# A change to a kernel

A Trainium2 kernel in Tile for eight cores. Each change is traced through the code before it is run; then its result is given, and at the end why.

## The inputs

From the reference program:

~~~python
kernel_name = 'mk_cond_resid_d4_seqx_r4_8c1319'
~~~

The reference program's inputs, by name, type and shape, before any split over the cores:

~~~text
x: bfloat16 [4, 512, 512]
fside_BxSx1_0: bfloat16 [4, 512, 1]
cond_2048: bfloat16 [4, 512]
L1_cond_W_emb: bfloat16 [512, 1024]
L1_cond_b_emb: bfloat16 [1024]
L1_cond_g_norm: bfloat16 [512]
L1_cond_W_qkv: bfloat16 [512, 1536]
L1_cond_g_q: bfloat16 [32]
L1_cond_g_k: bfloat16 [32]
L1_cond_W_out: bfloat16 [512, 512]
L2_cond_W_ih: bfloat16 [512, 1536]
L2_cond_W_hh: bfloat16 [512, 1536]
L2_cond_b_ih: bfloat16 [1536]
L2_cond_b_hh: bfloat16 [1536]
L3_cond_ada_w: bfloat16 [512, 3072]
L3_cond_ada_b: bfloat16 [3072]
L3_cond_qkv_w: bfloat16 [512, 6144]
L3_cond_qkv_b: bfloat16 [6144]
L3_cond_out_w: bfloat16 [2048, 512]
L3_cond_out_b: bfloat16 [512]
L3_cond_ffn_w1: bfloat16 [512, 2048]
L3_cond_ffn_b1: bfloat16 [2048]
L3_cond_ffn_w2: bfloat16 [2048, 512]
L3_cond_ffn_b2: bfloat16 [512]
~~~

## The kernel

This version passes the check below. Parts that the changes do not touch are left out, as marked.

~~~python
import numpy as np
import ml_dtypes
import concourse.bass as bass
import concourse.tile as tile
from concourse import mybir
from concourse.replica_groups import get_hbm_peer
from concourse.libnrt import PhysicalAddress, logical_to_physical_core_id
from concourse.kernels.custom_comms.operand import DstId, remote_transfer, get_peer_info
BF = mybir.dt.bfloat16
F32 = mybir.dt.float32
I32 = mybir.dt.int32
ALU = mybir.AluOpType
ACTF = mybir.ActivationFunctionType
AX = mybir.AxisListType
ds = bass.ds
KTOP = 5120
NIT = 7
def input_shard_spec():
    b = ("core_a", "core_b")
    return {
        "x": (b, None, None),
        "fside_BxSx1_0": (b, None, None),
        "cond_2048": (b, None),
        "L3_cond_out_w": ("hbm", None),
    }
def kernel(tc, ins, outs):
    nc = tc.nc
    out = outs[0]
    I = ins
    G = [list(range(8))]
    V, S, P, T, SP = nc.vector, nc.scalar, nc.gpsimd, nc.tensor, nc.sync
    mm = T.matmul
    pid = nc.partition_id()
    half = pid % 2
    with tc.sbuf_pool(name="sb", bufs=1) as sb, tc.psum_pool(name="psp", bufs=8) as psp, \
# ... lines 36 to 38 left out
        def st(shape, dt, name):
            return sb.tile(shape, dt, name=name)
        def ste(shape, dt, name):
            return ep.tile(shape, dt, name=name)
        def ps(dt=F32, n=512):
            return psp.tile([128, n], dt, name="ps", tag="ps")
# ... lines 45 to 47 left out
        with tc.collective(replica_groups=G, shared_outs=[c[:] for c in carr] + [xnO[:], yrc[:]],
                           sems=NIT + 3) as cc:
            def pair(sem, src, dst):
                for arm in tc.SwitchCoreId([mybir.EngineType.Pool], n=128):
                    hp = get_hbm_peer(arm.pa)
                    cc.remote_dma_fused([remote_transfer(
                        dst_ids=[DstId(rid=hp.peer_routing_id, pnc=hp.peer_pid)], dma_engine_mask=hp.peer_dma_mask,
                        remote_sem=sem.sem, src=src, dst=dst)])
                cc.wait_inc(sem, 16, acquire=[dst])
            eps = st([128, 1], F32, "eps")
            V.memset(eps[:], 1e-6)
            dumm = st([128, 2], F32, "dumm")
            S.activation(out=dumm[:, 0:1], in_=eps[:], func=ACTF.Exp)
            xt = ste([128, 4, 512], BF, "xt")
            vecA = ste([8, 128], BF, "vecA")
            vecB = ste([128, 128], BF, "vecB")
            own0, oth0 = half * 256, 256 - half * 256
            fs = I["fside_BxSx1_0"]
            SP.dma_start(out=xt[:, 0, :], in_=I["x"][0, ds(own0, 128), :])
            S.dma_start(out=vecA[0:2, :], in_=fs[0, ds(own0, 256), 0].rearrange("(a p) -> a p", p=128))
            SP.dma_start(out=xt[:, 1, :], in_=I["x"][0, ds(own0 + 128, 128), :])
            S.dma_start(out=vecA[2:4, :], in_=fs[0, ds(oth0, 256), 0].rearrange("(a p) -> a p", p=128))
            S.dma_start(out=vecA[4:8, :], in_=I["cond_2048"][0, :].rearrange("(a p) -> a p", p=128))
            for j in range(2):
                SP.dma_start(out=xt[:, 2 + j, :], in_=I["x"][0, ds(oth0 + j * 128, 128), :])
            identd = nc.inline_tensor(np.eye(128, dtype=np.float32), name="identf")
            identf = st([128, 128], F32, "identfs")
            S.dma_start(out=identf[:], in_=identd[:, :])
            condb = ste([128, 512], BF, "condb")
            SP.dma_start(out=condb[:], in_=I["cond_2048"][0:1, :].to_broadcast([128, 512]))
            probj = nc.inline_tensor(np.concatenate([
                2.0 ** (-3 - 0.5 * np.arange(2, 33)),
# ... lines 80 to 84 left out
            R = {"fs0": 0, "fs1": 2, "cond": 4}
            row = [0]
            def vrow(key, ap, n):
                SP.dma_start(out=vecB[row[0]:row[0] + n, :], in_=ap)
                R[key] = row[0] + 8
                row[0] += n
            def ldw(name, ap, kk, n, eng=SP, alloc=None):
                t = (alloc or ste)([128, kk, n], BF, name)
                eng.dma_start(out=t[:], in_=ap.rearrange("(k p) n -> p k n", p=128))
                return t
# ... lines 95 to 113 left out
            hfr = nc.inline_tensor(np.array([[0.0], [1.0]], np.float32), name="hfr")
            SP.dma_start(out=hf[:], in_=hfr[ds(half, 1), :].to_broadcast([128, 1]))
            w_out1 = ldw("w_out1", I["L1_cond_W_out"], 4, 512)
            w_ih = ldw("w_ih", I["L2_cond_W_ih"], 4, 1536, SP, st)
            w_hh = ldw("w_hh", I["L2_cond_W_hh"], 4, 1536, SP, st)
            ada_w = ldw("ada_w", I["L3_cond_ada_w"], 4, 3072, SP)
            onesf = st([128, 128], F32, "onesf")
            V.memset(onesf[:], 1.0)
            nhalfm = ste([128, 128], F32, "nhalfm")
            V.memset(nhalfm[:], -0.5)
            onesb = st([128, 128], BF, "onesb")
            V.memset(onesb[:], 1.0)
            onesn = st([128, 1], BF, "onesn")
            V.memset(onesn[:], 1.0 / 512)
            expo = st([128, 2], F32, "expo")
            V.memset(expo[:, 0:1], 0.637)
            V.memset(expo[:, 1:2], -0.5)
            def warm(src, m, n):
                p = ps()
                for _ in range(n):
                    mm(p[0:m, :], lhsT=src, rhs=w_qkv1[:, 0, 0:512], start=True, stop=True)
            vc = st([128, 136], F32, "vc")
            pv = ps(BF, 1024)
            T.transpose(pv[:, 0:8], vecA[:], ident[0:8, 0:8])
            V.tensor_copy(out=vc[:, 0:8], in_=pv[:, 0:8])
            def col(key, i=0, n=1):
                return vc[:, R[key] + i:R[key] + i + n]
            condT = st([128, 4], BF, "condT")
            V.tensor_copy(out=condT[:], in_=col("cond", 0, 4))
            rmax = ste([128, 4], F32, "rmax")
            e = ste([128, 4, 512], F32, "e")
# ... lines 145 to 148 left out
            for j in range(4):
                V.tensor_reduce(out=rmax[:, j:j + 1], in_=xt[:, j, :], axis=AX.X, op=ALU.max, negate=True)
                S.activation(out=e[:, j, :], in_=xt[:, j, :], func=ACTF.Exp, bias=rmax[:, j:j + 1], scale=1.0,
                             accum_out=rsum[:, j:j + 1])
            V.tensor_reduce(out=bnd[:, 1:2], in_=condb[:], axis=AX.X, op=ALU.max, apply_absolute_value=True)
            samp = ste([128, 4, 8], F32, "samp")
            for j in range(4):
# ... lines 156 to 191 left out
            ND = 960
            HALFA = (2048 - ND) * 64.0
            def count(t, nm):
                cD = ste([128, 1], F32, "cD" + nm)
                sA = ste([128, 1], F32, "sA" + nm)
                V.tensor_scalar(out=junk[:, 0:ND], in0=vf[:, 0:ND], scalar1=t, scalar2=0.0, op0=ALU.is_ge,
                                op1=ALU.add, accum_out=cD[:])
                S.activation(out=junk2[:, ND:2048], in_=vf[:, ND:2048], func=ACTF.Sign, bias=t, scale=-1.0, accum_out=sA[:])
                p = ps()
                mm(p[:, 0:1], lhsT=onesf[:], rhs=cD[:], start=True, stop=False)
                mm(p[:, 0:1], lhsT=nhalfm[:], rhs=sA[:], start=False, stop=True)
                return p[:, 0:1]
# ... lines 204 to 212 left out
            MG = 1.006
# ... lines 214 to 217 left out
            am = ste([128, 1], F32, "am")
            V.tensor_tensor(out=am[:], in0=u0[:], in1=u1[:], op=ALU.subtract)
            den = ste([128, 1], F32, "den")
            V.tensor_scalar(out=den[:], in0=pn1, scalar1=n0s[:], scalar2=None, op0=ALU.subtract)
            V.reciprocal(out=den[:], in_=den[:])
            qq = ste([128, 1], F32, "qq")
# ... lines 224 to 227 left out
            V.tensor_scalar(out=hi[:], in0=hi[:], scalar1=MG, scalar2=None, op0=ALU.mult)
            sH = ste([128, 1], F32, "sH")
            S.activation(out=junk2[:], in_=vf, func=ACTF.Sign, bias=hi[:], scale=-1.0, accum_out=sH[:])
            wv = e[:].rearrange("p a b -> p (a b)")
            lt = ste([128, 256], F32, "lt")
            P.tensor_scalar(out=lt[:], in0=vf[:, 1792:2048], scalar1=hi[:], scalar2=None, op0=ALU.is_lt)
            P.tensor_tensor(out=wv[:, 1792:2048], in0=lt[:], in1=vf[:, 1792:2048], op=ALU.mult)
            V.scalar_tensor_tensor(out=wv[:, 0:1792], in0=vf[:, 0:1792], scalar=hi[:], in1=vf[:, 0:1792],
                                   op0=ALU.is_lt, op1=ALU.mult)
            DR = 3
            steps = ste([128, DR], F32, "steps")
            js = ste([128, DR, 63], F32, "js")
            thr = ste([128, 1], F32, "thr")
            V.tensor_scalar(out=thr[:], in0=hi[:], scalar1=0.97, scalar2=None, op0=ALU.mult)
            for r in range(DR):
                V.tensor_scalar(out=steps[:, r:r + 1], in0=hi[:], scalar1=0.03 / 64.0 ** (r + 1), scalar2=None, op0=ALU.mult)
                V.tensor_scalar(out=js[:, r, :], in0=pcst[:, 62:125], scalar1=steps[:, r:r + 1], scalar2=None, op0=ALU.mult)
            prob = ste([128, 63], F32, "prob")
            V.tensor_scalar(out=prob[:], in0=js[:, 0, :], scalar1=thr[:], scalar2=None, op0=ALU.add)
            cand = ste([128, 8], F32, "cand")
            V.max(out=cand[:], in_=wv)
            pm_ = ps()
            mm(pm_[:, 0:1], lhsT=nhalfm[:], rhs=sH[:], start=True, stop=True)
            mcol = ste([128, 1], F32, "mcol")
            dig = ste([128, 1], F32, "dig")
            gv = gem[:].rearrange("p a b -> p (a b)")[:, 0:504].rearrange("p (a b) -> p a b", a=8)
            for r in range(DR):
                V.tensor_tensor(out=gv, in0=cand[:].unsqueeze(2).to_broadcast([128, 8, 63]),
                                in1=prob[:].unsqueeze(1).to_broadcast([128, 8, 63]), op=ALU.is_ge)
                if r == 0:
                    V.tensor_scalar(out=mcol[:], in0=pm_[:, 0:1], scalar1=-1.0, scalar2=KTOP - 131072 - 0.25, op0=ALU.mult,
                                    op1=ALU.add)
                pc = ps()
                for i in range(8):
                    mm(pc[:, 0:63], lhsT=onesb[:], rhs=gv[:, i, :], start=(i == 0), stop=(i == 7))
                warm(gv[:, 0, :], 63, 4 if r + 1 < DR else 8)
                if r + 1 < DR:
                    V.tensor_scalar(out=js[:, r + 1, :], in0=js[:, r + 1, :], scalar1=thr[:], scalar2=None, op0=ALU.add)
                V.tensor_scalar(out=j63[:, 0:63], in0=pc[:, 0:63], scalar1=mcol[:], scalar2=0.0, op0=ALU.is_ge,
                                op1=ALU.add, accum_out=dig[:])
                if r + 1 < DR:
                    V.scalar_tensor_tensor(out=prob[:], in0=steps[:, r:r + 1].to_broadcast([128, 63]), scalar=dig[:],
                                           in1=js[:, r + 1, :], op0=ALU.mult, op1=ALU.add)
                V.scalar_tensor_tensor(out=thr[:], in0=dig[:], scalar=steps[:, r:r + 1], in1=thr[:], op0=ALU.mult, op1=ALU.add)
            S.activation(out=dumm[:, 1:2], in_=sH[:], func=ACTF.Sqrt, scale=0.0)
            def matvec(w, kk, nchunk, rhs, name):
                p = ps()
                for m in range(nchunk):
                    for k in range(kk):
                        mm(p[:, m:m + 1], lhsT=w(k, m), rhs=rhs[:, k:k + 1], start=(k == 0), stop=(k == kk - 1))
                return p
            pv = ps(BF, 1024)
            T.transpose(pv[:, 0:128], vecB[:], ident[:])
            pe_ = matvec(lambda k, m: w_emb[:, k, m * 128:(m + 1) * 128], 4, 8, condT, "emb")
            x0 = ste([128, 4, 512], F32, "x0")
            mk = ste([128, 2, 512], BF, "mk")
            ssq = ste([128, 4], F32, "ssq")
            rst = ste([128, 4], F32, "rst")
            rsi = ste([128, 4], F32, "rsi")
            xn = ste([128, 4, 512], BF, "xn")
            xnT = ste([128, 4, 4, 128], BF, "xnT")
            qT = ste([128, 4, 4, 256], BF, "qT")
            P.memset(qT[:], 0.0)
            kT = ste([128, 4, 512], BF, "kT")
            Va = ste([128, 4, 16, 33], BF, "Va")
            V.memset(Va[:, :, :, 32:33], 1.0)
            ss1 = ste([128, 8], F32, "ss1")
            A1 = ste([128, 4], F32, "A1")
            gq = ste([128, 1], F32, "gq")
            pkq = {}
            nrm = {}
            def st_a(j):
                V.scalar_tensor_tensor(out=x0[:, j, :], in0=v[:, j, :], scalar=thr[:], in1=xt[:, j, :], op0=ALU.is_ge,
                                       op1=ALU.add)
                S.activation(out=junk[:, j * 512:(j + 1) * 512], in_=x0[:, j, :], func=ACTF.Square,
                             accum_out=ssq[:, j:j + 1])
                S.activation(out=rst[:, j:j + 1], in_=ssq[:, j:j + 1], func=ACTF.Sqrt, bias=eps[:], scale=1.0 / 512)
            def st_b(j):
                V.reciprocal(out=rsi[:, j:j + 1], in_=rst[:, j:j + 1])
                V.tensor_scalar(out=xn[:, j, :], in0=x0[:, j, :], scalar1=rsi[:, j:j + 1], scalar2=None, op0=ALU.mult)
                p = ps(BF, 1024)
                for c in range(4):
                    T.transpose(p[:, c * 128:(c + 1) * 128], xn[:, j, c * 128:(c + 1) * 128], ident[:])
                for c in range(4):
                    if c < 2:
                        V.tensor_scalar(out=xnT[:, j, c, :], in0=p[:, c * 128:(c + 1) * 128], scalar1=A1[:, c:c + 1],
                                        scalar2=ss1[:, 4 + c:5 + c], op0=ALU.mult, op1=ALU.add)
                    else:
                        S.activation(out=xnT[:, j, c, :], in_=p[:, c * 128:(c + 1) * 128], func=ACTF.Identity,
                                     scale=A1[:, c:c + 1], bias=ss1[:, 4 + c:5 + c])
            def st_c(j):
                lst = []
                nq = 2 if j < 2 else 1
                sq = ep.tile([128, 2, 512], BF, name="sq", bufs=2)
# ... lines 322 to 330 left out
                n_ = ep.tile([128, 2, 16], F32, name="nrm", bufs=2)
# ... lines 332 to 336 left out
            def st_d(j):
                n_ = nrm.pop(j)
                lst = pkq.pop(j)
                ri = ep.tile([128, 2, 16], F32, name="nri", bufs=2)
                V.reciprocal(out=ri[:, 0:len(lst), :], in_=n_[:, 0:len(lst), :])
                outs_ = []
                for i, p in enumerate(lst):
                    kn = ep.tile([128, 512], BF, name="kn", bufs=4)
                    V.tensor_tensor(out=kn[:].rearrange("p (h d) -> p h d", d=32), in0=p[:].rearrange("p (h d) -> p h d", d=32),
                                    in1=ri[:, i, :].unsqueeze(2).to_broadcast([128, 16, 32]), op=ALU.mult)
                    outs_.append(kn)
                nrm[j] = outs_
            def st_e(j):
                for i, kn in enumerate(nrm.pop(j)):
                    p = ps(BF, 1024)
                    for c in range(4):
                        T.transpose(p[:, c * 128:(c + 1) * 128], kn[:, c * 128:(c + 1) * 128], ident[:])
                    pv4 = p[:, 0:512].rearrange("p (c t) -> p c t", c=4)
                    if i == 0:
                        S.activation(out=kT[:, :, j * 128:(j + 1) * 128], in_=pv4, func=ACTF.Copy, scale=col("g_k"))
                    else:
                        for r in range(4):
                            rs = slice(r * 32, (r + 1) * 32)
                            if r % 2:
                                S.activation(out=qT[rs, r, :, j * 128:(j + 1) * 128], in_=pv4[rs], func=ACTF.Copy, scale=gq[rs, :])
                            else:
                                V.tensor_scalar(out=qT[rs, r, :, j * 128:(j + 1) * 128], in0=pv4[rs], scalar1=gq[rs, :],
                                                scalar2=None, op0=ALU.mult)
            st_a(0)
            V.tensor_copy(out=vc[:, 8:136], in_=pv[:, 0:128])
            V.tensor_tensor(out=ss1[:], in0=pe_[:, 0:8], in1=col("b_emb", 0, 8), op=ALU.add)
            V.scalar_tensor_tensor(out=A1[:], in0=ss1[:, 0:4], scalar=1.0, in1=col("g_norm", 0, 4), op0=ALU.add,
                                   op1=ALU.mult)
            V.tensor_scalar(out=gq[:], in0=col("g_q"), scalar1=float(32 ** -0.5), scalar2=None, op0=ALU.mult)
            for f_, j in ((st_a, 1), (st_b, 0), (st_a, 2), (st_b, 1), (st_c, 0), (st_a, 3), (st_b, 2), (st_c, 1), (st_d, 0),
                          (st_b, 3), (st_e, 0), (st_c, 2), (st_d, 1), (st_e, 1), (st_c, 3), (st_d, 2), (st_e, 2), (st_d, 3),
                          (st_e, 3)):
                f_(j)
            for j in range(2):
                P.tensor_scalar(out=mk[:, j, :], in0=v[:, j, :], scalar1=thr[:], scalar2=None, op0=ALU.is_ge)
            pa_ = matvec(lambda k, m: ada_w[:, k, m * 128:(m + 1) * 128], 4, 24, condT, "ada")
            ada = st([128, 24], F32, "ada")
            V.tensor_tensor(out=ada[:], in0=pa_[:, 0:24], in1=col("ada_b", 0, 24), op=ALU.add)
            sc1p = st([128, 4], F32, "sc1p")
            V.tensor_scalar(out=sc1p[:], in0=ada[:, 4:8], scalar1=1.0, scalar2=None, op0=ALU.add)
# ... lines 382 to 387 left out
            def l1_s(h):
                c = h // 4
                pt = ep.tile([128, 4, 256], BF, name="pt1", bufs=3)
                for j2 in range(2):
                    p = ps()
                    for jj in range(2):
                        j = j2 * 2 + jj
                        mm(p[:, jj * 256:(jj + 1) * 256], lhsT=kT[:, c, j * 128:(j + 1) * 128],
                           rhs=qT[:, h % 4, c, :], start=True, stop=True)
                    S.activation(out=pt[:, j2 * 2:j2 * 2 + 2, :].rearrange("p a b -> p (a b)"), in_=p[:], func=ACTF.Exp)
                return pt
            def l1_o(h, pt, p):
                for qb in range(2):
                    for j in range(4):
                        o = (qb * 4 + h % 4) * 33
                        mm(p[:, o:o + 33], lhsT=pt[:, j, qb * 128:(qb + 1) * 128], rhs=Va[:, j, h, :],
                           start=(j == 0), stop=(j == 3))
            def l1_n(c, p):
                for qb in range(2):
                    pov = p[:, qb * 132:(qb + 1) * 132].rearrange("p (h d) -> p h d", d=33)
                    V.reciprocal(out=rec[:, qb, c * 4:c * 4 + 4], in_=pov[:, :, 32])
                    V.tensor_tensor(out=o1[:, qb, c * 128:(c + 1) * 128].rearrange("p (h d) -> p h d", d=32),
                                    in0=pov[:, :, 0:32],
                                    in1=rec[:, qb, c * 4:c * 4 + 4].unsqueeze(2).to_broadcast([128, 4, 32]), op=ALU.mult)
            def l1_t(c):
                p = ps(BF, 1024)
                for qb in range(2):
                    T.transpose(p[:, qb * 128:(qb + 1) * 128], o1[:, qb, c * 128:(c + 1) * 128], ident[:])
                V.tensor_copy(out=oT[:, c, :], in_=p[:, 0:256])
# ... lines 417 to 453 left out
            V.tensor_scalar(out=h0m[:], in0=col("cond", 0, 4), scalar1=hf[:], scalar2=-1.0,
                            op0=ALU.mult, op1=ALU.mult)
            V.tensor_tensor(out=h0m[:], in0=h0m[:], in1=col("cond", 0, 4), op=ALU.add)
            gi = st([128, 2, 12, 128], BF, "gi")
            for i, m in enumerate((0, 1, 2, 3, 8, 9, 10, 11, 4, 5, 6, 7)):
# ... lines 459 to 462 left out
                if i % 2:
                    V.tensor_scalar(out=gi[:, :, m, :], in0=pp, scalar1=gib[:, m:m + 1], scalar2=None, op0=ALU.add)
                else:
                    S.activation(out=gi[:, :, m, :], in_=pp, func=ACTF.Identity, bias=gib[:, m:m + 1], scale=1.0)
            epool.__exit__(None, None, None)
            lpool_cm = tc.sbuf_pool(name="late", bufs=1, reuse_waits="tile")
            lp = lpool_cm.__enter__()
            def stl(shape, dt, name, tag=None):
                return lp.tile(shape, dt, name=name, tag=tag or name)
            w_qkv3 = stl([128, 4, 3, 1024], BF, "w_qkv3")
            for i in range(3):
                SP.dma_start(out=w_qkv3[:, :, i, :],
                             in_=I["L3_cond_qkv_w"][:, ds(i * 2048 + half * 1024, 1024)].rearrange("(k p) n -> p k n", p=128))
            w_out3 = ldw("w_out3", I["L3_cond_out_w"], 8, 512, S, stl)
            w1 = ldw("w1", I["L3_cond_ffn_w1"], 4, 2048, SP, stl)
            w2 = ldw("w2", I["L3_cond_ffn_w2"], 16, 512, S, stl)
            Hs = [[st([128, 4, 129], BF, f"H{s}{q}") for q in range(2)] for s in range(2)]
            zs = [st([128, 4, 129], BF, f"z{s}") for s in range(2)]
            bs = [st([128, 4, 129], BF, f"b{s}") for s in range(2)]
            for s in range(2):
                P.memset(zs[s][:, :, 0:1], 0.0)
            pg = ps()
            g2b = st([128, 4], BF, "g2b")
            V.tensor_copy(out=g2b[:], in_=g2)
            for c in range(4):
                mm(pg[:, c * 128:(c + 1) * 128], lhsT=g2b[:, c:c + 1].to_broadcast([128, 128]), rhs=ident[:], start=True, stop=True)
            g2r = stl([128, 512], BF, "g2r")
            V.tensor_copy(out=g2r[:], in_=pg[:])
            w2done = 0
            for it in range(NIT):
                cur, nxt = it % 2, 1 - it % 2
                HAn, HBn = Hs[0][nxt], Hs[1][nxt]
                if it < 1:
                    ci = h0m
                else:
                    ci = wk.tile([128, 4], F32, name="ci")
                    V.scalar_tensor_tensor(out=ci[:], in0=carr[it - 1][:], scalar=hf[:], in1=h0m[:], op0=ALU.mult,
                                           op1=ALU.add)
                for s in range(2):
                    Hc, Hn = Hs[s][cur], Hs[s][nxt]
                    r_ = wk.tile([128, 4, 128], BF, name="r_")
                    t1 = wk.tile([128, 4, 128], BF, name="t1")
                    zm = wk.tile([128, 4, 128], BF, name="zm")
                    n_ = wk.tile([128, 4, 128], BF, name="n_")
                    if it == 0:
                        srcr, srcz = gi[:, s, 0:4, :], gi[:, s, 4:8, :]
                    else:
# ... lines 510 to 517 left out
                        srcr, srcz = (q[:].rearrange("p (a b) -> p a b", a=4) for q in (pr, pz))
                    S.activation(out=r_[:], in_=srcr, func=ACTF.Sigmoid)
                    for c in range(4):
                        if it == 0:
                            V.tensor_scalar(out=t1[:, c, :], in0=r_[:, c, :], scalar1=col("b_hh", 8 + c), scalar2=None, op0=ALU.mult)
                        else:
                            V.scalar_tensor_tensor(out=t1[:, c, :], in0=pn[:, c * 128:(c + 1) * 128], scalar=col("b_hh", 8 + c),
                                                   in1=r_[:, c, :], op0=ALU.add, op1=ALU.mult)
                    V.tensor_tensor(out=t1[:], in0=t1[:], in1=gi[:, s, 8:12, :], op=ALU.add)
                    S.activation(out=zm[:], in_=srcz, func=ACTF.Sigmoid, scale=-1.0)
                    S.activation(out=n_[:], in_=t1[:], func=ACTF.Tanh)
                    S.activation(out=zs[s][:, :, 1:129], in_=srcz, func=ACTF.Sigmoid)
                    V.tensor_tensor(out=bs[s][:, :, 1:129], in0=n_[:], in1=zm[:], op=ALU.mult)
                    V.tensor_copy(out=bs[s][:, :, 0], in_=ci[:] if s == 0 else HAn[:, :, 128])
                    fl = "p a b -> p (a b)"
                    V.tensor_tensor_scan(out=Hn[:].rearrange(fl), data0=zs[s][:].rearrange(fl), data1=bs[s][:].rearrange(fl),
                                         initial=0.0, op0=ALU.mult, op1=ALU.add)
                if it < NIT - 1:
                    cout = wk.tile([128, 4], BF, name="cout")
                    V.tensor_copy(out=cout[:], in_=HBn[:, :, 128])
                    pair(cc.sems[it], cout[:], carr[it][:])
                if it >= 2:
                    for _ in range(min(4, 16 - w2done)):
                        P.tensor_tensor(out=w2[:, w2done, :], in0=w2[:, w2done, :], in1=g2r[:], op=ALU.mult)
                        w2done += 1
            assert w2done == 16
            fin = NIT % 2
            x2T = st([128, 4, 256], F32, "x2T")
            x2b = stl([128, 4, 256], BF, "x2b")
            def ln_block(xf, xb, scp, sh, dst):
                sq_ = lp.tile([128, 4, 128], BF, name="lnq", bufs=2)
                S.activation(out=sq_[:], in_=xb, func=ACTF.Square)
                p = ps()
                for i, src in ((0, xb), (1, sq_[:])):
                    for k in range(4):
                        mm(p[:, i:i + 1], lhsT=src[:, k, :], rhs=onesn[:, 0:1], start=(k == 0), stop=(k == 3))
                m2 = lp.tile([128, 4], F32, name="lnm", bufs=2)
                V.tensor_copy(out=m2[:, 0:1], in_=p[:, 0:1])
                V.tensor_tensor(out=m2[:, 1:2], in0=m2[:, 0:1], in1=m2[:, 0:1], op=ALU.mult)
                V.tensor_scalar(out=m2[:, 1:2], in0=p[:, 1:2], scalar1=m2[:, 1:2], scalar2=0.0, op0=ALU.subtract, op1=ALU.max)
                V.tensor_scalar(out=m2[:, 2:3], in0=m2[:, 1:2], scalar1=1e-6, scalar2=None, op0=ALU.add)
                rn = lp.tile([128, 2], F32, name="lnr", bufs=2)
                P.tensor_tensor(out=rn[:, 0:1], in0=m2[:, 2:3], in1=expo[:, 1:2], op=ALU.pow)
                V.tensor_scalar(out=rn[:, 1:2], in0=m2[:, 0:1], scalar1=rn[:, 0:1], scalar2=-1.0, op0=ALU.mult, op1=ALU.mult)
                pb = ps()
                for i in range(2):
                    mm(pb[:, i * 128:(i + 1) * 128], lhsT=rn[:, i:i + 1].to_broadcast([128, 128]), rhs=identf[:],
                       start=True, stop=True)
                t = lp.tile([128, 4, 128], F32, name="lnt", bufs=2)
                V.tensor_tensor(out=t[:], in0=xf, in1=pb[:, 0:128].unsqueeze(1).to_broadcast([128, 4, 128]), op=ALU.mult)
                t2 = lp.tile([128, 4, 128], BF, name="lnt2", bufs=2)
                V.tensor_tensor(out=t2[:], in0=t[:], in1=pb[:, 128:256].unsqueeze(1).to_broadcast([128, 4, 128]), op=ALU.add)
                for c in range(4):
                    V.tensor_scalar(out=dst[:, c, :], in0=t2[:, c, :], scalar1=scp[:, c:c + 1], scalar2=sh[:, c:c + 1],
                                    op0=ALU.mult, op1=ALU.add)
            xnS = stl([128, 2, 4, 128], BF, "xnS")
            for s in range(2):
                tk = slice(s * 128, (s + 1) * 128)
                V.tensor_tensor(out=x2b[:, :, tk], in0=x1T[:, :, tk], in1=Hs[s][fin][:, :, 1:129], op=ALU.add)
                P.tensor_tensor(out=x2T[:, :, tk], in0=x1T[:, :, tk], in1=Hs[s][fin][:, :, 1:129], op=ALU.add)
                ln_block(x2T[:, :, tk], x2b[:, :, tk], sc1p[:], sh1, xnS[:, s, :, :])
                pair(cc.sems[NIT + s], xnS[:, s, :, :], xnO[:, s, :, :])
            qk3 = stl([128, 16, 512], BF, "qk3")
            q3, k3 = qk3[:, 0:8, :], qk3[:, 8:16, :]
            v3 = stl([128, 4, 8, 129], BF, "v3")
            V.memset(v3[:, :, :, 128:129], 1.0)
            def l3_v(o, s):
                src = (xnS, xnO)[o]
                for n in range(2):
                    p = ps()
                    for k in range(4):
                        mm(p[:], lhsT=src[:, s, k, :], rhs=w_qkv3[:, k, 2, n * 512:(n + 1) * 512], start=(k == 0), stop=(k == 3))
                    dst = v3[:, o * 2 + s, n * 4:(n + 1) * 4, 0:128]
                    if n:
                        S.activation(out=dst, in_=p[:].rearrange("p (h d) -> p h d", d=128), func=ACTF.Copy)
                    else:
                        V.tensor_copy(out=dst, in_=p[:].rearrange("p (h d) -> p h d", d=128))
            def l3_kq(o):
                src = (xnS, xnO)[o]
                for (dst, i, b) in ((k3, 1, "bk"), (q3, 0, "bq")):
                    for h in range(8):
                        p = ps()
                        for k in range(4):
                            mm(p[:, 0:256].rearrange("p (s t) -> p s t", s=2), lhsT=w_qkv3[:, k, i, h * 128:(h + 1) * 128],
                               rhs=src[:, :, k, :], start=(k == 0), stop=(k == 3))
                        if h % 2 == 0:
                            V.tensor_scalar(out=dst[:, h, o * 256:(o + 1) * 256], in0=p[:, 0:256], scalar1=col(b, h),
                                            scalar2=None, op0=ALU.add)
                        else:
                            S.activation(out=dst[:, h, o * 256:(o + 1) * 256], in_=p[:, 0:256], func=ACTF.Identity,
                                         bias=col(b, h), scale=1.0)
            l3_v(0, 0)
            l3_v(0, 1)
            l3_kq(0)
            l3_v(1, 0)
            l3_v(1, 1)
            l3_kq(1)
            bvb = st([128, 8], BF, "bvb")
            V.tensor_copy(out=bvb[:], in_=col("bv", 0, 8))
            pbv = matvec(lambda k, m: w_out3[:, k, m * 128:(m + 1) * 128], 8, 4, bvb, "bv")
            bvw = st([128, 4], F32, "bvw")
            V.tensor_copy(out=bvw[:], in_=pbv[:, 0:4])
            o3 = stl([128, 8, 512], BF, "o3")
            def att_s(h):
                pt = lp.tile([128, 4, 512], BF, name="pt3", bufs=2)
                for j in range(4):
                    p = ps()
                    mm(p[:], lhsT=k3[:, h, j * 128:(j + 1) * 128], rhs=q3[:, h, :], start=True, stop=True)
                    S.activation(out=pt[:, j, :], in_=p[:], func=ACTF.Exp, scale=float(128 ** -0.5))
                return pt
            def att_o(h, pt):
                on = lp.tile([128, 4, 128], BF, name="on", bufs=2)
                for q2 in range(2):
# ... lines 631 to 637 left out
                    rc = lp.tile([128, 2], F32, name="rc", bufs=4)
# ... lines 639 to 641 left out
                return on
            def att_t(h, on):
                p = ps(BF, 1024)
                for qb in range(4):
                    T.transpose(p[:, qb * 128:(qb + 1) * 128], on[:, qb, :], ident[:])
                V.tensor_copy(out=o3[:, h, :], in_=p[:, 0:512])
# ... lines 648 to 683 left out
            for s in range(2):
                tk = slice(s * 128, (s + 1) * 128)
                V.tensor_tensor(out=x2g[:, :, tk], in0=x2g[:, :, tk], in1=yrc[:, :, tk], op=ALU.add)
                for m in range(4):
                    V.scalar_tensor_tensor(out=x3T[:, m, tk], in0=py[s * 2 + m // 2][:, (m % 2) * 128:(m % 2 + 1) * 128],
                                           scalar=g1[:, m:m + 1], in1=x2g[:, m, tk], op0=ALU.mult, op1=ALU.add)
                V.tensor_copy(out=x3n[:, :, tk], in_=x3T[:, :, tk])
        gat = lp.tile([128, 4, 8, 256], BF, name="gat", tag="qk3")
        with tc.collective(replica_groups=G, shared_outs=[gat[:]], sems=4, stream="g") as c2:
            xn2 = stl([128, 2, 4, 128], BF, "xn2")
            hT = stl([128, 16, 256], BF, "hT", "o3")
            for s in range(2):
                tk = slice(s * 128, (s + 1) * 128)
                ln_block(x3T[:, :, tk], x3n[:, :, tk], sc2p[:], sh2, xn2[:, s, :, :])
            for s in range(2):
                tk = slice(s * 128, (s + 1) * 128)
                for m in range(0, 16, 2):
                    p = ps()
                    for mi in range(2):
                        for k in range(4):
                            mm(p[:, mi * 128:(mi + 1) * 128], lhsT=w1[:, k, (m + mi) * 128:(m + mi + 1) * 128],
                               rhs=xn2[:, s, k, :], start=(k == 0), stop=(k == 3))
                    for mi in range(2):
                        S.activation(out=hT[:, m + mi, tk], in_=p[:, mi * 128:(mi + 1) * 128], func=ACTF.Gelu,
                                     bias=col("ffn_b1", m + mi), scale=1.0)
            bg = st([128, 4], BF, "bg")
            V.tensor_tensor(out=bg[:], in0=g2, in1=col("ffn_b2", 0, 4), op=ALU.mult)
            P.tensor_tensor(out=x3b[:], in0=x3T[:], in1=x2T[:], op=ALU.add)
            outv = out.rearrange("b t f -> (b t) f").rearrange("(r a p) f -> p a r f", a=2, p=128)
            fo = stl([128, 4, 256], BF, "fo")
            for pi in range(4):
                tb, ch = pi // 2, pi % 2
                tk = slice(tb * 128, (tb + 1) * 128)
                cs = slice(ch * 256, (ch + 1) * 256)
                p = ps()
                for m in range(15):
                    mm(p[:, 0:256], lhsT=hT[:, m, tk], rhs=w2[:, m, cs], start=(m == 0), stop=False)
                for c in range(2):
                    pc_ = p[:, c * 128:(c + 1) * 128]
                    mm(pc_, lhsT=x3b[:, ch * 2 + c, tk], rhs=ident[:], start=False, stop=False)
                    mm(pc_, lhsT=bg[:, ch * 2 + c:ch * 2 + c + 1].to_broadcast([128, 128]), rhs=ident[:], start=False, stop=False)
                mm(p[:, 0:256], lhsT=hT[:, 15, tk], rhs=w2[:, 15, cs], start=False, stop=True)
                V.tensor_copy(out=fo[:, pi, :], in_=p[:, 0:256])
                inc = c2.remote_dma_broadcast_einops(gat[:, pi, :, :], fo[:, pi, :], remote_sem=c2.sems[pi],
                                                     repeat="R p f -> S p R f")
                c2.wait_inc(c2.sems[pi], inc, acquire=[gat[:, pi, :, :]])
                for r4 in range(2):
                    (SP if r4 else S).dma_start(out=outv[:, tb, r4 * 4:(r4 + 1) * 4, cs], in_=gat[:, pi, r4 * 4:(r4 + 1) * 4, :])
        lpool_cm.__exit__(None, None, None)
~~~

## The check

Each version is built for the chip and then run in the instruction-level simulator with its race detector on. The run must end, and the outputs must be finite and agree with the reference within bounds. A version can fail by a data race, a semaphore race, a deadlock, NaN or inf, wrong values, a read of memory that it has not written, or a refusal by the build. The simulator fills memory that was never written with NaN and refuses most reads of bytes that still belong to an earlier tile. Tile gives a tile its slot at its first write; tiles of one tag take their slots in the order in which the code first writes them, while other ready work may be reordered; a deadlock over slots is found when the kernel is built. The race detector takes semaphore waits and drains, with what follows from them, as order. Queue order serves between TensorE's matmuls and transposes, except in the row-tile case below; on another engine it does not order a compute instruction's write after an earlier compute instruction's read, whatever the distance. It also counts as data races, when nothing orders them, two engines on one PSUM bank and 32-partition quadrant, reads included; two matmuls from different row tiles of one tiling mode into one bank and quadrant; and two Pool instructions in which different Q7 cores both read or both write the same 16 partitions, the cores being counted from each operand's start partition. A wait on an engine's compute instruction covers its earlier compute instructions. Most reads of SBUF or PSUM bytes last written under another tensor's name are refused, padding included.

## Change 1, to the kernel above

~~~diff
--- before.py
+++ after.py
@@ -128,10 +128,10 @@
             expo = st([128, 2], F32, "expo")
             V.memset(expo[:, 0:1], 0.637)
             V.memset(expo[:, 1:2], -0.5)
-            def warm(src, m, n):
+            def warm(n):
                 p = ps()
                 for _ in range(n):
-                    mm(p[0:m, :], lhsT=src, rhs=w_qkv1[:, 0, 0:512], start=True, stop=True)
+                    tc.keep_in_program_order(mm(p[:, :], lhsT=onesb[:], rhs=w_qkv1[:, 0, 0:512], start=True, stop=True))
             vc = st([128, 136], F32, "vc")
             pv = ps(BF, 1024)
             T.transpose(pv[:, 0:8], vecA[:], ident[0:8, 0:8])
@@ -234,6 +234,23 @@
             P.tensor_tensor(out=wv[:, 1792:2048], in0=lt[:], in1=vf[:, 1792:2048], op=ALU.mult)
             V.scalar_tensor_tensor(out=wv[:, 0:1792], in0=vf[:, 0:1792], scalar=hi[:], in1=vf[:, 0:1792],
                                    op0=ALU.is_lt, op1=ALU.mult)
+            def matvec(w, kk, nchunk, rhs, name):
+                p = ps()
+                for m in range(nchunk):
+                    for k in range(kk):
+                        mm(p[:, m:m + 1], lhsT=w(k, m), rhs=rhs[:, k:k + 1], start=(k == 0), stop=(k == kk - 1))
+                return p
+            pv = ps(BF, 1024)
+            T.transpose(pv[:, 0:128], vecB[:], ident[:])
+            pe_ = matvec(lambda k, m: w_emb[:, k, m * 128:(m + 1) * 128], 4, 8, condT, "emb")
+            ss1 = ste([128, 8], F32, "ss1")
+            A1 = ste([128, 4], F32, "A1")
+            gq = ste([128, 1], F32, "gq")
+            V.tensor_copy(out=vc[:, 8:136], in_=pv[:, 0:128])
+            V.tensor_tensor(out=ss1[:], in0=pe_[:, 0:8], in1=col("b_emb", 0, 8), op=ALU.add)
+            V.scalar_tensor_tensor(out=A1[:], in0=ss1[:, 0:4], scalar=1.0, in1=col("g_norm", 0, 4), op0=ALU.add,
+                                   op1=ALU.mult)
+            V.tensor_scalar(out=gq[:], in0=col("g_q"), scalar1=float(32 ** -0.5), scalar2=None, op0=ALU.mult)
             DR = 3
             steps = ste([128, DR], F32, "steps")
             js = ste([128, DR, 63], F32, "js")
@@ -260,7 +277,7 @@
                 pc = ps()
                 for i in range(8):
                     mm(pc[:, 0:63], lhsT=onesb[:], rhs=gv[:, i, :], start=(i == 0), stop=(i == 7))
-                warm(gv[:, 0, :], 63, 4 if r + 1 < DR else 8)
+                warm(3 if r + 1 < DR else 8)
                 if r + 1 < DR:
                     V.tensor_scalar(out=js[:, r + 1, :], in0=js[:, r + 1, :], scalar1=thr[:], scalar2=None, op0=ALU.add)
                 V.tensor_scalar(out=j63[:, 0:63], in0=pc[:, 0:63], scalar1=mcol[:], scalar2=0.0, op0=ALU.is_ge,
@@ -270,15 +287,6 @@
                                            in1=js[:, r + 1, :], op0=ALU.mult, op1=ALU.add)
                 V.scalar_tensor_tensor(out=thr[:], in0=dig[:], scalar=steps[:, r:r + 1], in1=thr[:], op0=ALU.mult, op1=ALU.add)
             S.activation(out=dumm[:, 1:2], in_=sH[:], func=ACTF.Sqrt, scale=0.0)
-            def matvec(w, kk, nchunk, rhs, name):
-                p = ps()
-                for m in range(nchunk):
-                    for k in range(kk):
-                        mm(p[:, m:m + 1], lhsT=w(k, m), rhs=rhs[:, k:k + 1], start=(k == 0), stop=(k == kk - 1))
-                return p
-            pv = ps(BF, 1024)
-            T.transpose(pv[:, 0:128], vecB[:], ident[:])
-            pe_ = matvec(lambda k, m: w_emb[:, k, m * 128:(m + 1) * 128], 4, 8, condT, "emb")
             x0 = ste([128, 4, 512], F32, "x0")
             mk = ste([128, 2, 512], BF, "mk")
             ssq = ste([128, 4], F32, "ssq")
@@ -291,9 +299,6 @@
             kT = ste([128, 4, 512], BF, "kT")
             Va = ste([128, 4, 16, 33], BF, "Va")
             V.memset(Va[:, :, :, 32:33], 1.0)
-            ss1 = ste([128, 8], F32, "ss1")
-            A1 = ste([128, 4], F32, "A1")
-            gq = ste([128, 1], F32, "gq")
             pkq = {}
             nrm = {}
             def st_a(j):
@@ -363,11 +368,6 @@
                                 V.tensor_scalar(out=qT[rs, r, :, j * 128:(j + 1) * 128], in0=pv4[rs], scalar1=gq[rs, :],
                                                 scalar2=None, op0=ALU.mult)
             st_a(0)
-            V.tensor_copy(out=vc[:, 8:136], in_=pv[:, 0:128])
-            V.tensor_tensor(out=ss1[:], in0=pe_[:, 0:8], in1=col("b_emb", 0, 8), op=ALU.add)
-            V.scalar_tensor_tensor(out=A1[:], in0=ss1[:, 0:4], scalar=1.0, in1=col("g_norm", 0, 4), op0=ALU.add,
-                                   op1=ALU.mult)
-            V.tensor_scalar(out=gq[:], in0=col("g_q"), scalar1=float(32 ** -0.5), scalar2=None, op0=ALU.mult)
             for f_, j in ((st_a, 1), (st_b, 0), (st_a, 2), (st_b, 1), (st_c, 0), (st_a, 3), (st_b, 2), (st_c, 1), (st_d, 0),
                           (st_b, 3), (st_e, 0), (st_c, 2), (st_d, 1), (st_e, 1), (st_c, 3), (st_d, 2), (st_e, 2), (st_d, 3),
                           (st_e, 3)):
@@ -473,9 +473,14 @@
             for i in range(3):
                 SP.dma_start(out=w_qkv3[:, :, i, :],
                              in_=I["L3_cond_qkv_w"][:, ds(i * 2048 + half * 1024, 1024)].rearrange("(k p) n -> p k n", p=128))
-            w_out3 = ldw("w_out3", I["L3_cond_out_w"], 8, 512, S, stl)
-            w1 = ldw("w1", I["L3_cond_ffn_w1"], 4, 2048, SP, stl)
-            w2 = ldw("w2", I["L3_cond_ffn_w2"], 16, 512, S, stl)
+            w_out3 = stl([128, 8, 512], BF, "w_out3")
+            w1 = stl([128, 4, 2048], BF, "w1")
+            w2 = stl([128, 16, 512], BF, "w2")
+            def part(dst, src, k0, k1):
+                tc.keep_in_program_order(S.dma_start(
+                    out=dst[:, k0:k1, :], in_=src[k0 * 128:k1 * 128, :].rearrange("(k p) n -> p k n", p=128)))
+            late = [(w2, I["L3_cond_ffn_w2"], 0, 8), (w2, I["L3_cond_ffn_w2"], 8, 16), (w_out3, I["L3_cond_out_w"], 0, 8),
+                    (w1, I["L3_cond_ffn_w1"], 0, 2), (w1, I["L3_cond_ffn_w1"], 2, 4)]
             Hs = [[st([128, 4, 129], BF, f"H{s}{q}") for q in range(2)] for s in range(2)]
             zs = [st([128, 4, 129], BF, f"z{s}") for s in range(2)]
             bs = [st([128, 4, 129], BF, f"b{s}") for s in range(2)]
@@ -536,9 +541,12 @@
                     cout = wk.tile([128, 4], BF, name="cout")
                     V.tensor_copy(out=cout[:], in_=HBn[:, :, 128])
                     pair(cc.sems[it], cout[:], carr[it][:])
-                if it >= 2:
+                if 1 <= it <= 5:
+                    part(*late[it - 1])
+                if it >= 3:
                     for _ in range(min(4, 16 - w2done)):
-                        P.tensor_tensor(out=w2[:, w2done, :], in0=w2[:, w2done, :], in1=g2r[:], op=ALU.mult)
+                        tc.keep_in_program_order(
+                            P.tensor_tensor(out=w2[:, w2done, :], in0=w2[:, w2done, :], in1=g2r[:], op=ALU.mult))
                         w2done += 1
             assert w2done == 16
             fin = NIT % 2
@@ -554,22 +562,24 @@
                 m2 = lp.tile([128, 4], F32, name="lnm", bufs=2)
                 V.tensor_copy(out=m2[:, 0:1], in_=p[:, 0:1])
                 V.tensor_tensor(out=m2[:, 1:2], in0=m2[:, 0:1], in1=m2[:, 0:1], op=ALU.mult)
-                V.tensor_scalar(out=m2[:, 1:2], in0=p[:, 1:2], scalar1=m2[:, 1:2], scalar2=0.0, op0=ALU.subtract, op1=ALU.max)
-                V.tensor_scalar(out=m2[:, 2:3], in0=m2[:, 1:2], scalar1=1e-6, scalar2=None, op0=ALU.add)
-                rn = lp.tile([128, 2], F32, name="lnr", bufs=2)
-                P.tensor_tensor(out=rn[:, 0:1], in0=m2[:, 2:3], in1=expo[:, 1:2], op=ALU.pow)
-                V.tensor_scalar(out=rn[:, 1:2], in0=m2[:, 0:1], scalar1=rn[:, 0:1], scalar2=-1.0, op0=ALU.mult, op1=ALU.mult)
+                V.tensor_scalar(out=m2[:, 2:3], in0=p[:, 1:2], scalar1=m2[:, 1:2], scalar2=0.0, op0=ALU.subtract, op1=ALU.max)
+                rn = lp.tile([128, 1], F32, name="lnr", bufs=2)
+                P.tensor_scalar(out=rn[:], in0=m2[:, 2:3], scalar1=1e-6, scalar2=-0.5, op0=ALU.add, op1=ALU.pow)
                 pb = ps()
-                for i in range(2):
-                    mm(pb[:, i * 128:(i + 1) * 128], lhsT=rn[:, i:i + 1].to_broadcast([128, 128]), rhs=identf[:],
-                       start=True, stop=True)
+                mm(pb[:, 0:128], lhsT=m2[:, 0:1].to_broadcast([128, 128]), rhs=identf[:], start=True, stop=True)
+                pr_ = ps()
+                mm(pr_[:, 0:128], lhsT=rn[:, 0:1].to_broadcast([128, 128]), rhs=identf[:], start=True, stop=True)
                 t = lp.tile([128, 4, 128], F32, name="lnt", bufs=2)
-                V.tensor_tensor(out=t[:], in0=xf, in1=pb[:, 0:128].unsqueeze(1).to_broadcast([128, 4, 128]), op=ALU.mult)
+                V.tensor_tensor(out=t[:], in0=xf, in1=pb[:, 0:128].unsqueeze(1).to_broadcast([128, 4, 128]), op=ALU.subtract)
                 t2 = lp.tile([128, 4, 128], BF, name="lnt2", bufs=2)
-                V.tensor_tensor(out=t2[:], in0=t[:], in1=pb[:, 128:256].unsqueeze(1).to_broadcast([128, 4, 128]), op=ALU.add)
+                V.tensor_tensor(out=t2[:], in0=t[:], in1=pr_[:, 0:128].unsqueeze(1).to_broadcast([128, 4, 128]), op=ALU.mult)
                 for c in range(4):
-                    V.tensor_scalar(out=dst[:, c, :], in0=t2[:, c, :], scalar1=scp[:, c:c + 1], scalar2=sh[:, c:c + 1],
-                                    op0=ALU.mult, op1=ALU.add)
+                    if c % 2 == 0:
+                        V.tensor_scalar(out=dst[:, c, :], in0=t2[:, c, :], scalar1=scp[:, c:c + 1], scalar2=sh[:, c:c + 1],
+                                        op0=ALU.mult, op1=ALU.add)
+                    else:
+                        S.activation(out=dst[:, c, :], in_=t2[:, c, :], func=ACTF.Identity, scale=scp[:, c:c + 1],
+                                     bias=sh[:, c:c + 1])
             xnS = stl([128, 2, 4, 128], BF, "xnS")
             for s in range(2):
                 tk = slice(s * 128, (s + 1) * 128)
@@ -606,6 +616,7 @@
                         else:
                             S.activation(out=dst[:, h, o * 256:(o + 1) * 256], in_=p[:, 0:256], func=ACTF.Identity,
                                          bias=col(b, h), scale=1.0)
+            tc.keep_in_program_order(S.activation(out=dumm[:, 0:1], in_=eps[:], func=ACTF.Exp))
             l3_v(0, 0)
             l3_v(0, 1)
             l3_kq(0)
@@ -708,7 +719,7 @@
                                      bias=col("ffn_b1", m + mi), scale=1.0)
             bg = st([128, 4], BF, "bg")
             V.tensor_tensor(out=bg[:], in0=g2, in1=col("ffn_b2", 0, 4), op=ALU.mult)
-            P.tensor_tensor(out=x3b[:], in0=x3T[:], in1=x2T[:], op=ALU.add)
+            tc.keep_in_program_order(P.tensor_tensor(out=x3b[:], in0=x3T[:], in1=x2T[:], op=ALU.add))
             outv = out.rearrange("b t f -> (b t) f").rearrange("(r a p) f -> p a r f", a=2, p=128)
             fo = stl([128, 4, 256], BF, "fo")
             for pi in range(4):
~~~

### Trace

1. The hunks in order:
 - `warm(n)`: full `p[:, :]`, stationary `onesb`, held in program order.
 - `matvec`, the second `pv`, `pe_`, `ss1`, `A1`, `gq` and the `vc[:, 8:136]` copy move ahead of the digit search. Tag "ps" and the ep pool are touched.
 - `warm(3 or 8)` in the DR loop; the old blocks are removed in three places.
 - `w_out3`, `w1`, `w2` become bare late-pool tiles, filled by five `S.dma_start` parts.
 - In the NIT loop, parts go out at it 1 to 5 and w2 scaling starts at it 3.
 - `ln_block`: new variance chain, `rn` [128,1], two PSUM tiles `pb` and `pr_`, and `dst` split between V and S.
 - A second Exp into `dumm[:, 0:1]`.
 - `x3b` addition held in order.

2. Warm-up. `mm(p[:, :], lhsT=onesb[:], rhs=w_qkv1[:, 0, 0:512], ...)` has K=128, M=128, N=512 fp32, exactly one 2 KiB bank. Both operands are bf16. `V.memset(onesb[:], 1.0)` writes `onesb` before the loop, and the old call already read `w_qkv1` here. Each repeat has `start=True`, so nothing accumulates, and nobody reads `p`. Rounds 0 and 1 issue 3 and round 2 issues 8. The old call read `gv`; dropping that read removes a wait on the next rewrite of `gv`. Does any hidden line call `warm` with three arguments? The printed lines show only the loop's call; the left-out lines cannot settle more.

3. PSUM slots around the move. The new first-write order is pv, pe_, pm_, then pc and warm's p per round. `pv` is read by the copy and `pe_` by the `ss1` addition, both coded before `pm_` is written, so both can retire early. `pm_` lives until `mcol` in round 0. Across three rounds at most pm_, two pc and two warm tiles need overlap, under 8. Could holding warm in program order close a slot cycle? Warm at r=0 needs a slot whose older owner is read only by instructions coded earlier, such as the copy of `pv`. Their inputs are `vecB` by DMA and `w_emb`, neither of which depends on warm. No cycle forms.

4. Producers of the moved reads. `T.transpose(pv[:, 0:128], vecB[:], ident[:])` reads rows written by the `vrow` DMAs; `vrow` is defined before and its calls lie in left-out lines ahead of the `w_out1` load, since `R` keys must exist before `col` is called. `col("b_emb", 0, 8)`, `col("g_norm", 0, 4)` and `col("g_q")` index columns 8 and above of `vc`, written by `V.tensor_copy(out=vc[:, 8:136], ...)` one line earlier. That is the same engine, where the Trainium skill warns that the drain does not make a read after a write safe; Tile emits the wait from its tracking. `condT` comes from the earlier columns. `ss1` adds `pe_` in PSUM to an SBUF operand, so one PSUM input. `A1`, `ss1` and `gq` are bound before `st_b` and `st_e` run. The copy writes columns 8:136 while 0:8 stays intact, and the later `pv4` is another name. The ep tiles keep their sizes, so space is unchanged.

5. Late weights. Shapes: w2 [128,16,512]; part 0:8 reads source rows 0:1024 and 8:16 reads rows 1024:2048. w_out3 takes rows 0:1024. w1 parts take rows 0:256 and 256:512 with 2048 columns. Every destination is fully covered. Trips: it=1 loads late[0], it=2 late[1], it=3 late[2], it=4 late[3], it=5 late[4]; it=0 and it=6 load none, so the index stays in 0..4.
 Scaling: it=3 does rows 0-3, it=4 rows 4-7, it=5 rows 8-11, it=6 rows 12-15. `assert w2done == 16` holds. Row 8 at it=5 needs the part issued at it=2. The code issues each part before its first scaling, so Tile sees a read after a DMA write and waits on it.

6. Can these DMAs hang or read stale bytes? The late pool opens with `reuse_waits="tile"` over ep memory, so a first write waits for readers of the covered tiles, all coded before the loop. The S queue then carries part 0 at it=1 behind earlier activations; none of those waits on w2. Pool's held scaling at it=3 follows `pair(cc.sems[3], ...)`, and all cores send in that same order. Its w2 wait goes to a DMA that S issues at it=1, and S at it=1 waits only on work coded earlier. No ring of waits appears. The scaling is in place from partition 0, so each Q7 core keeps its own 16 partitions. `w_out3` is read first by `pbv` and `w1` by the FFN, both coded after the loop.

7. `ln_block` arithmetic. m2[0]=mean, m2[1]=mean², m2[2]=max(E[x²]-mean², 0). `rn` = (m2[2]+1e-6)^(-0.5) on Pool, both operands SBUF; `pow` already ran on Pool in the passing code, now with immediates in `tensor_scalar`. With lhsT a broadcast column and rhs identity, output [i,j] = mean of token j; `pr_` gives rn of token j likewise. t = x - mean and t2 = t·rn, which equals the old x·rn - mean·rn. Is a sign lost? No: the old -1.0 is replaced by `ALU.subtract` with in0=xf. Variance is clamped at zero, so no NaN arises.

8. `ln_block` engines and storage. `pb` and `pr_` are separate PSUM tiles, hence separate banks, each read by V with one PSUM input. Both lhsT and rhs are fp32. Column 3 of `m2` is never read, and `rn` [128,1] is fully written. The final loop gives V c=0,2 and S c=1,3, on disjoint 128-element blocks of `dst`; S takes `scale` and `bias` as [P,1] slices of the ada-derived tiles, and Identity on S is used elsewhere with such pointers. `pair` reads the whole `xnS[:, s]`, so Tile must wait on both writers, which are both recorded. Per call three PSUM tiles are taken, each with readers that follow directly. For the FFN, `xn2` has the same two writers.

9. Remaining places. `dumm[:, 0:1]` is rewritten by S only, from `eps`, which persists in sb; nobody reads it. `x3b` sits on Pool, after the second `ln_block`'s `rn` and before the broadcasts; its inputs `x3T` and `x2T` are complete by then, and PE reads `x3b` after it. The broadcasts wait on `fo`, coded later, so holding the addition early creates no cycle. `expo[:, 1:2]` is merely unused.

10. Weighing. No step left a fault open. The riskiest new access is Pool's `w2[:, w2done, :]` against the split loads; it closes because the part for rows 0-7 is coded at it=1 and rows 8-15 at it=2, ahead of scaling at it=3 and it=5. Residual doubt lies with how the held order meets slot allocation, and with Pool's fused add and pow. The forecast is a pass.

Verdict before the run: it passes the check (chance of passing: 83 in 100).

### Result

The version was refused by the build.

~~~text
AssertionError: tensor_scalar on nc.gpsimd: op0=add and op1=pow must each be one of bypass, add, subtract, mult, max, min, is_equal, is_gt, is_ge, is_le, is_lt, the Pool engine's TENSOR_SCALAR op set (neuron-cc: NCC_IXCG966 "Instruction engine check failed (Pool)"; a bit-vector op pair is a Vector-engine-only form there, NCC_IBIR766). not_equal and the bit-vector ops run on nc.vector.tensor_scalar; divide, pow, mod and abs_max on neither engine's tensor_scalar
~~~

## Trying a fix

The build refuses a `tensor_scalar` on `nc.gpsimd` whose `op0=add` and `op1=pow` must each be in Pool's listed set; `add` is in it, `pow` is not. The changed `ln_block` holds that pair in `P.tensor_scalar(out=rn[:], ..., scalar1=1e-6, scalar2=-0.5, op0=ALU.add, op1=ALU.pow)`. The kernel before the change added 1e-6 on V and raised to the power with `P.tensor_tensor` against `expo[:, 1:2]`, which holds -0.5; step 7 carried that form's legality over to another instruction. The message excludes `pow` from V's `tensor_scalar` too, so moving the line to V is no cure. A repair must supply the sum by an allowed operation and the power by Pool's `tensor_tensor`. Column 3 of `m2` is free for the sum. No other printed `tensor_scalar` uses `pow`.

~~~diff
--- before.py
+++ after.py
@@ -565,5 +565,6 @@
                 V.tensor_scalar(out=m2[:, 2:3], in0=p[:, 1:2], scalar1=m2[:, 1:2], scalar2=0.0, op0=ALU.subtract, op1=ALU.max)
                 rn = lp.tile([128, 1], F32, name="lnr", bufs=2)
-                P.tensor_scalar(out=rn[:], in0=m2[:, 2:3], scalar1=1e-6, scalar2=-0.5, op0=ALU.add, op1=ALU.pow)
+                V.tensor_scalar(out=m2[:, 3:4], in0=m2[:, 2:3], scalar1=1e-6, scalar2=None, op0=ALU.add)
+                P.tensor_tensor(out=rn[:], in0=m2[:, 3:4], in1=expo[:, 1:2], op=ALU.pow)
                 pb = ps()
                 mm(pb[:, 0:128], lhsT=m2[:, 0:1].to_broadcast([128, 128]), rhs=identf[:], start=True, stop=True)
~~~

The sum and the power now use the forms that built before the change, with operands of one column and 128 partitions each. `m2` has four columns, so no space is added, and Tile orders V's write of column 3 before Pool's read. `expo` persists in the sb pool. The main risk is a second fault that the refusal hid: the build stopped inside `ln_block`, before simulation, so the split weight loads and the held order are still untried. Chance of passing: 83 in 100.

The patched version passed the check.

The pass confirms that the refused instruction was the only fault the check finds; the patched version was not run on a chip. The patch cures it, adding no order beyond the data's own. It gives up the fusion of the add and the power: one more Vector instruction returns, while the other hunks stay, none tested alone. The add could also stay on Pool in its own `tensor_scalar`, since `add` is in the listed set. The text before the run was too strict in saying that the power must come from Pool's `tensor_tensor`: `st_a` and `st_b` form an inverse root with `ACTF.Sqrt` and `V.reciprocal`, though that form was not tried here.

## Why change 1 failed

The rule that decides the case is the build's: the ops that a `tensor_scalar` may take depend on the instruction and its engine, not on the engine alone. The message itself states it. Before the change, the power went through Pool's `tensor_tensor` with the exponent held in a column, which that op set does not govern, and the epsilon was added by an instruction of its own.

On a chip. The build refuses this version, so no program exists and nothing reaches a chip.

The trace in hindsight. Step 7 went wrong: "`pow` already ran on Pool in the passing code, now with immediates in `tensor_scalar`." It noticed the change of instruction and let the old one vouch for the new. The printed code showed the warning sign: the kernel kept a column of `expo` filled with -0.5 just to pass a constant exponent as a tensor. Every printed `tensor_scalar` on Pool before the change used only a comparison (`is_lt`, `is_ge`). Step 10 named "Pool's fused add and pow" as residual doubt, yet forecast a pass at 83.

Step 9 called `expo[:, 1:2]` "merely unused"; that lost use was the trace of the same swap, and the patched version reads the column again.

To carry over. When a change moves an op into a `tensor_scalar`, alone or fused with another, check each op against the set that this instruction has on its engine; the same op passing in `tensor_tensor` on the same engine proves nothing for it.
